# A change to a kernel

A Trainium2 kernel in raw Bass. Each change is traced through the code before it is run; then its result is given, and at the end why.

## The inputs

From the reference program:

~~~python
kernel_name = 'mk_gnn_resnorm_d4_gnn_r8_16e9f8'
~~~

The reference program's inputs, by name, type and shape:

~~~text
x: float32 [6250, 256]
src: int32 [100000]
dst: int32 [100000]
edge_attr3_1x1: float32 [100000, 1, 1]
edge_weight: float32 [100000]
L0_gnn_W1: float32 [256, 256]
L0_gnn_att_src1: float32 [4, 64]
L0_gnn_att_dst1: float32 [4, 64]
L0_gnn_b1: float32 [256]
L0_gnn_W2: float32 [256, 256]
L0_gnn_att_src2: float32 [4, 64]
L0_gnn_att_dst2: float32 [4, 64]
L0_gnn_b2: float32 [256]
L1_gnn_W1_rel: float32 [256, 256]
L1_gnn_b1: float32 [256]
L1_gnn_W1_root: float32 [256, 256]
L1_gnn_W2_rel: float32 [256, 256]
L1_gnn_b2: float32 [256]
L1_gnn_W2_root: float32 [256, 256]
L1_gnn_W3_rel: float32 [256, 256]
L1_gnn_b3: float32 [256]
L1_gnn_W3_root: float32 [256, 256]
L2_gnn_w1: float32 [256, 256]
L2_gnn_gamma1: float32 [256]
L2_gnn_beta1: float32 [256]
L2_gnn_w2: float32 [256, 256]
L2_gnn_eps_weight: float32 [1]
L2_gnn_gamma_h: float32 [256]
L2_gnn_beta_h: float32 [256]
L3_gnn_W: float32 [256, 256]
L3_gnn_w_att_src: float32 [1, 4, 64]
L3_gnn_w_att_dst: float32 [1, 4, 64]
~~~

## The kernel

This version passes the check below. Parts that the changes do not touch are left out, as marked.

~~~python
from contextlib import ExitStack
import concourse.bass as bass
from concourse import mybir
P = 128
N = 6250
E = 100000
D = 256
H = 4
C = D // H
NT = -(-N // P)
NTP = NT + NT % 2
NP = NTP * P
SP_, SC = 125, 800
U = 8
SLOTS = 4
BY_GATHER = 2
FAR = 2.0 ** 100
NCH = -(-(E // P + 1 + NT) // (U * SLOTS)) * U * SLOTS
EP = NCH * P
RUN = NCH // 32
RL = RUN * P
LOW, HIGH = 128, NT
RW = 4
MSG_ONE = D
MSG_P = D + 1
MSG_M = D + 1 + H
MSGW = D + 1 + 2 * H
NEG = -1.0e30
NO_NODE = -1.0
SLOPE = 0.2
EPS = 1e-5
ALU = mybir.AluOpType
ACT = mybir.ActivationFunctionType
AX = mybir.AxisListType
F32 = mybir.dt.float32
BF16 = mybir.dt.bfloat16
U16 = mybir.dt.uint16
I32 = mybir.dt.int32
assert E == SP_ * SC and NCH % (U * SLOTS) == 0 and NCH * P >= E + NT * (P - 1)
class Steps:
    def __init__(self, eng, sem):
        self.eng, self.sem, self.n = eng, sem, 0
    def __call__(self, ins):
        ins.then_inc(self.sem, 1)
        self.n += 1
        self.eng.wait_ge(self.sem, self.n)
def repeat_inner(ap, n):
    return ap.unsqueeze(2).to_broadcast([ap.shape[0], ap.shape[1], n])
def by_chunk(heads):
    return heads[:].rearrange("p h c -> p c h")
def pipeline(eng, *parts, slots=2):
    lags = [lag for _, lag in parts]
    peel = -(-(max(lags) + slots) // slots) * slots
    def step(n, r):
        for body, lag in parts:
            if not isinstance(n, int):
                body(n - lag if lag else n, (r - lag) % slots, False)
            elif 0 <= n - lag < NTP:
                body(n - lag, (n - lag) % slots, n - lag < slots)
    for n in range(peel):
        step(n, n % slots)
# ... lines 62 to 64 left out
    for n in range(NTP // slots * slots, NTP + max(lags)):
        step(n, n % slots)
def before(t, n):
    return isinstance(t, int) and t < n
def repeat_outer(ap, n):
    return ap.unsqueeze(1).to_broadcast([ap.shape[0], n, ap.shape[1]])
class Mem:
    def __init__(self, nc, ctx, phase):
        self.nc, self.ctx, self.phase, self.sems = nc, ctx, phase, []
    def sb(self, name, shape, dt=F32):
        return self.ctx.enter_context(self.nc.sbuf_tensor(f"{self.phase}_{name}", shape, dt))
    def ps(self, name, shape, dt=F32):
        return self.ctx.enter_context(self.nc.psum_tensor(f"{self.phase}_{name}", shape, dt))
    def sem(self, name):
        if not self.sems:
            self.ctx.callback(self.clear)
        self.sems.append(self.nc.alloc_semaphore(f"{self.phase}_{name}"))
        return self.sems[-1]
    def clear(self):
        self.nc.clear_and_free_semaphores(self.sems)
        self.nc.all_engine_barrier()
def setup_phase(nc, k, src, dst, ew, dist, x, table_x):
    with ExitStack() as ctx:
# ... lines 88 to 91 left out
        after = m.sb("after", [P, SC], I32)
        falls = m.sb("falls", [P, SC])
        fall = m.sb("fall", [P, 1])
        fall_ps = m.ps("fall_ps", [P, 512])
        const_all, fall_made, fall_summed = m.sem("const_all"), m.sem("fall_made"), m.sem("fall_summed")
        edges_in = m.sem("edges_in")
# ... lines 98 to 119 left out
        def _(pool):
            st = Steps(pool, const)
            pool.iota(k.chunk_no[:], [[P * P, NQ]], base=0, channel_multiplier=P,
                      allow_small_or_imprecise_dtypes=True)
            pool.iota(k.iota[:], [[1, P]], base=0, channel_multiplier=0,
                      allow_small_or_imprecise_dtypes=True)
            st(pool.memset(k.ident[:], 0.0))
            st(pool.affine_select(out=k.ident[:], in_=k.ident[:], compare_op=ALU.not_equal, fill=1.0,
                                  base=0, pattern=[[-1, P]], channel_multiplier=1))
            pool.iota(k.partition[:], [[0, 1]], base=0, channel_multiplier=1,
                      allow_small_or_imprecise_dtypes=True)
            st(pool.memset(k.before[:], 1.0))
            st(pool.affine_select(out=k.before[:], in_=k.before[:], compare_op=ALU.is_ge, fill=0.0,
                                  base=-1, pattern=[[1, P]], channel_multiplier=-1))
            pool.memset(k.ones[:], 1.0).then_inc(const_all, 1)
# ... lines 135 to 149 left out
        def _(pe):
            pe.wait_ge(const_all, 1)
            pe.wait_ge(fall_made, 1)
            pe.matmul(fall_ps[0:1, 0:1], fall[0:SP_], k.ones[0:SP_, 0:1], start=True, stop=True).then_inc(fall_summed, 1)
NQ = NCH // P + 1
def tiles_of_chunks(dve, st, k, ends, chunk_at):
    st(dve.tensor_tensor(chunk_at[:], repeat_inner(k.chunk_no[:], NT), repeat_outer(ends[:, 0:NT], NQ), ALU.is_ge))
    st(dve.tensor_reduce(k.tile_of[:], chunk_at[:], AX.X, ALU.add))
    st(dve.tensor_scalar(k.tile_of[:], k.tile_of[:], float(NT - 1), None, op0=ALU.min))
    for n, step in enumerate((MSGW, 3 * 2 * H)):
        st(dve.tensor_scalar(chunk_at[:, :, 0], k.tile_of[:], float(step), None, op0=ALU.mult))
        st(dve.tensor_copy(k.tile_off_i[:, n, :], chunk_at[:, :, 0]))
def place_sorted_phase(nc, k, rec_in, rec_to):
    with ExitStack() as ctx:
# ... lines 164 to 182 left out
        valid = m.sb("valid", [P, NQ, P])
        total_ps = m.ps("total_ps", [P, 512])
        dv, counted, masked = m.sem("dve"), m.sem("counted"), m.sem("masked")
        zero_made, rec_stored, totals_made, totals_summed = (
# ... lines 187 to 190 left out
        S = slice(0, SP_)
        nf, rest = NCH // P, NCH % P
        @block.sync
        def _(sp):
            sp.dma_start(rec_in[0:E].rearrange("(p s) w -> p (s w)", p=SP_),
                         k.rec[S].rearrange("p a b -> p (a b)")).then_inc(rec_stored, 16)
            sp.wait_ge(zero_made, 1)
            sp.dma_start(rec_in[E:E + P], zero[:]).then_inc(rec_stored, 16)
            sp.wait_ge(struck, 2)
            by_rows = rec_to.rearrange("(c e) w -> c (e w)", e=P)
            sp.dma_start(by_rows[0:nf * P].rearrange("(q p) x -> p q x", p=P),
                         rec[:, 0:nf].rearrange("p q e w -> p q (e w)")).then_inc(stored, 16)
            sp.dma_start(by_rows[nf * P:NCH], rec[0:rest, nf].rearrange("p e w -> p (e w)")).then_inc(stored, 16)
            sp.wait_ge(stored, 32)
        @block.gpsimd
        def _(pool):
            pool.wait_ge(rec_stored, 32)
            pool.wait_ge(off_made, 1)
            for q in range(NQ):
                pool.indirect_dma_start(
                    out=rec[:, q].rearrange("p e w -> p (e w)"), out_offset=None, in_=rec_in,
                    in_offset=bass.IndirectOffsetOnAxis(ap=off_i[:, q:q + 1], axis=0)).then_inc(rec_loaded, 16)
        @block.tensor
        def _(pe):
            pe.wait_ge(totals_made, 1)
            pe.matmul(total_ps[:, 0:NT], k.ones[S, :], totals[S, :], start=True, stop=True).then_inc(totals_summed, 1)
        @block.vector
        def _(dve):
# ... lines 219 to 224 left out
            def find(t, s):
                dve.tensor_scalar(mask[S, s], key[S], k.iota[S, bass.ds(t, 1)], None, op0=ALU.is_equal).then_inc(masked, 1)
            def count(t, s):
                dve.wait_ge(masked, t + 1)
                dve.tensor_reduce(totals[S, bass.ds(t, 1)], mask[S, s], AX.X, ALU.add).then_inc(counted, 1)
# ... lines 230 to 254 left out
            st(dve.tensor_tensor(shift[:], shift[:], size[:], ALU.add))
            st(dve.tensor_tensor(chunk_at[:], repeat_inner(k.tile_of[:], NT), repeat_outer(k.iota[:, 0:NT], NQ), ALU.is_equal))
            for of_tile, of_chunk in ((shift, off), (real_end, left)):
                st(dve.tensor_tensor(picked[:], chunk_at[:], repeat_outer(of_tile[:], NQ), ALU.mult))
                st(dve.tensor_reduce(of_chunk[:], picked[:], AX.X, ALU.add))
            st(dve.tensor_tensor(off[:], off[:], k.chunk_no[:], ALU.add))
# ... lines 261 to 264 left out
            for rows, qs in ((slice(0, P), slice(0, nf)), (slice(0, rest), slice(nf, NQ))):
                n = qs.stop - qs.start
                here = rec[rows, qs]
                st(dve.tensor_tensor(valid[rows, qs], repeat_outer(k.iota[rows, :], n), repeat_inner(left[rows, qs], P), ALU.is_lt))
                st(dve.tensor_scalar(here[:, :, :, 1], here[:, :, :, 1], -NO_NODE, None, op0=ALU.add))
                for w in range(RW):
# ... lines 271 to 279 left out
        def _(sp):
            for n in range(2):
                sp.dma_start(tile_dram[n, 0:nf * P].rearrange("(q p) -> p q", p=P), k.tile_off_i[:, n, 0:nf],
                             allow_slow_non_contiguous=True).then_inc(stored, 16)
                sp.dma_start(tile_dram[n, nf * P:NCH].rearrange("(p q) -> p q", q=1),
                             k.tile_off_i[0:NCH - nf * P, n, nf:nf + 1]).then_inc(stored, 16)
            sp.wait_ge(stored, 64)
            for n, row in enumerate((k.tile_off, k.tile_off_a)):
                sp.dma_start(row[0:1, :], tile_dram[n:n + 1, :]).then_inc(stored, 16)
            sp.wait_ge(stored, 96)
def sort_phase(nc, k, name, buckets, high, rec_to):
    CB = 8
    with ExitStack() as ctx:
# ... lines 293 to 310 left out
        before_ps = m.ps("before_ps", [P, 512])
        total_ps = m.ps("total_ps", [P, 512])
        dv = m.sem(f"dve")
        in_loop = m.sem(f"bucket_steps")
# ... lines 315 to 322 left out
        S = slice(0, SP_)
        @block.sync
        def _(sp):
            if high:
                sp.wait_ge(pads_made, 1)
                sp.dma_start(rec_to.rearrange("(p q) w -> p (q w)", p=P),
                             pads[:].rearrange("p a b -> p (a b)")).then_inc(pads_stored, 16)
        @block.vector
        def _(dve):
# ... lines 332 to 336 left out
            if high:
                st(dve.tensor_scalar(pos[S], key_i[S], 7, None, op0=ALU.arith_shift_right))
            else:
                st(dve.tensor_scalar(pos[S], key_i[S], LOW - 1, None, op0=ALU.bitwise_and))
            st(dve.tensor_copy(key[S], pos[S]))
# ... lines 342 to 344 left out
            with dve.Fori(0, buckets) as b:
                dve.tensor_scalar(mask[S], key[S], k.iota[S, bass.ds(b, 1)], None,
                                  op0=ALU.is_equal).then_inc(in_loop, 1)
                dve.wait_ge(in_loop, b * 4 + 1)
# ... lines 349 to 368 left out
            with dve.Fori(0, buckets) as b:
                dve.tensor_scalar(count[S], key[S], k.iota[S, bass.ds(b, 1)], base[S, bass.ds(b, 1)],
                                  op0=ALU.is_equal, op1=ALU.mult).then_inc(in_loop2, 1)
                dve.wait_ge(in_loop2, b * 2 + 1)
# ... lines 373 to 377 left out
        def _(pe):
            pe.wait_ge(totals_made, 1)
            pe.matmul(before_ps[:, 0:buckets], k.before[S, :], totals[S, 0:buckets], start=True, stop=True)
            pe.matmul(total_ps[:, 0:buckets], k.ones[S, :], totals[S, 0:buckets], start=True,
                      stop=True).then_inc(base_ps_made, 1)
        @block.scalar
        def _(act):
            def fill(s, at):
                act.copy(pos_ring[S, s, :], pos[S, bass.ds(at, CB)])
                act.copy(rec_ring[S, s].rearrange("p a b -> p (a b)"),
                         k.rec[S].rearrange("p a b -> p (a b)")[:, bass.ds(at * RW, CB * RW)]).then_inc(ring_full, 1)
            act.wait_ge(pos_made, 1)
            for s in range(2):
                fill(s, s * CB)
            with act.Fori(1, SC // CB // 2) as i:
                for s in range(2):
                    act.wait_ge(scattered[s], i * (16 * CB))
                    fill(s, (i * 2 + s) * CB)
# ... lines 396 to 414 left out
            def _(sp):
                sp.dma_start(k.rec[0:SP_].rearrange("p a b -> p (a b)"),
                             rec_to.rearrange("(p s) w -> p (s w)", p=SP_)).then_inc(loaded, 16)
                sp.wait_ge(loaded, 16)
def edges_phase(nc, k, rec_hi, rec_rows, flags_dram):
    with ExitStack() as ctx:
# ... lines 421 to 429 left out
        row = m.sb("row", [1, 3, P])
        tp = [m.ps(f"tp{n}", [P, P]) for n in range(2)]
        rows_ps = m.ps("rows_ps", [P, 512])
        rec_ps = [m.ps(f"rec_ps{n}", [P, RW, P]) for n in range(2)]
        loaded, dv, stored = m.sem("loaded"), m.sem("dve"), m.sem("stored")
        rec_turned, rec_made = m.sem("rec_turned"), m.sem("rec_made")
# ... lines 436 to 443 left out
        def _(sp):
            by_rows = rec_hi.rearrange("(c e) w -> c (e w)", e=P)
            sp.dma_start(rec_rows[:, 0:nf].rearrange("p q e w -> p q (e w)"),
                         by_rows[0:nf * P].rearrange("(q p) x -> p q x", p=P)).then_inc(loaded, 16)
            sp.dma_start(rec_rows[0:rest, nf].rearrange("p e w -> p (e w)"), by_rows[nf * P:NCH]).then_inc(loaded, 16)
            sp.wait_ge(breaks_made, 1)
            sp.dma_start(flags_dram, breaks[:]).then_inc(stored, 16)
            sp.wait_ge(stored, 16)
        @block.vector
        def _(dve):
# ... lines 454 to 457 left out
            dve.wait_ge(rec_made, len(columns))
            dve.tensor_copy(dst4[:], repeat_outer(rec[:, 1, :], H)).then_inc(dst4_made, 1)
            st(dve.tensor_copy(k.src[:], rec[:, 0, :]))
            st(dve.tensor_scalar(low_i[:], k.src[:], 7, None, op0=ALU.arith_shift_right))
# ... lines 462 to 522 left out
def codes_phase(nc, k, rec, codes_dram):
    nf, rest = NCH // P, NCH % P
    with ExitStack() as ctx:
        m = Mem(nc, ctx, "codes")
        ints = m.sb("ints", [P, 2, nf + 1, P], I32)
        low = m.sb("low", [P, 2, nf + 1, P], I32)
        none = m.sb("none", [P, nf + 1, P])
        codes = m.sb("codes", [P, 3, nf + 1, P], BF16)
        dv, made, stored = m.sem("dve"), m.sem("made"), m.sem("stored")
        block = ctx.enter_context(nc.Block())
        @block.sync
        def _(sp):
            sp.wait_ge(made, 1)
            for n in range(3):
                row = codes_dram[n].rearrange("(c e) -> c e", e=P)
                sp.dma_start(row[0:nf * P].rearrange("(q p) e -> p q e", p=P), codes[:, n, 0:nf]).then_inc(stored, 16)
                sp.dma_start(row[nf * P:NCH], codes[0:rest, n, nf]).then_inc(stored, 16)
            sp.wait_ge(stored, 96)
        @block.vector
        def _(dve):
            st = Steps(dve, dv)
            for rows, qs in ((slice(0, P), slice(0, nf)), (slice(0, rest), slice(nf, nf + 1))):
                at = (rows, qs)
                st(dve.tensor_scalar(none[at], rec[rows, qs, :, 1], 0.0, float(8 * P), op0=ALU.is_lt, op1=ALU.mult))
                for n in range(2):
                    st(dve.tensor_scalar(rec[rows, qs, :, n], rec[rows, qs, :, n], 0.0, None, op0=ALU.max))
                    st(dve.tensor_copy(ints[rows, n, qs], rec[rows, qs, :, n]))
                    st(dve.tensor_scalar(low[rows, n, qs], ints[rows, n, qs], P - 1, None, op0=ALU.bitwise_and))
                st(dve.tensor_tensor(codes[rows, 0, qs], low[rows, 1, qs], none[at], ALU.add))
                st(dve.tensor_copy(codes[rows, 1, qs], low[rows, 0, qs]))
                st(dve.tensor_scalar(ints[rows, 0, qs], ints[rows, 0, qs], 7, None, op0=ALU.arith_shift_right))
                st(dve.tensor_copy(codes[rows, 2, qs], ints[rows, 0, qs]))
            dve.sem_inc(made, 1)
class Ring:
    def __init__(self, m):
        self.messages = m.sb("messages", [P, SLOTS, U, MSGW])
        self.index = m.sb("index", [P, SLOTS, U], I32)
        self.gathered = [m.sem(f"gathered{s}") for s in range(SLOTS)]
    def gather(self, pool, table, s):
        for j in range(U):
            pool.indirect_dma_start(
                out=self.messages[:, s, j, 0:D], out_offset=None, in_=table,
                in_offset=bass.IndirectOffsetOnAxis(ap=self.index[:, s, j:j + 1], axis=0),
            ).then_inc(self.gathered[s], 16)
def aggregate_phase(nc, k, name, table, acc, scale, head_scale, softmax, width, started=None):
    with ExitStack() as ctx:
        m = Mem(nc, ctx, name)
        slots = started or Ring(m)
        ring, index, gathered = slots.messages, slots.index, slots.gathered
        member = m.sb("member", [P, 2, U, P])
        sums = [m.ps(f"sums{j}", [P, 512]) for j in range(U)]
        turn = m.sem("gather_turn")
        index_ready = m.sem("index_ready")
        set_up = m.sem("set_up")
        prepared = m.sem("prepared")
        member_made = m.sem("member_made")
        chunk_summed = m.sem("chunk_summed")
        chunk_added = m.sem("chunk_added")
        half_cleared = m.sem("half_cleared")
        block = ctx.enter_context(nc.Block())
        half = NTP * MSGW // 2
        assert head_scale == (started is not None)
        units = NCH // U
        @block.gpsimd
        def _(pool):
            if started:
                pool.memset(acc[:, half:], 0.0).then_inc(half_cleared, 1)
            with pool.Fori(1 if started else 0, units // SLOTS) as i:
                for s in range(SLOTS):
                    pool.wait_ge(index_ready, i * SLOTS + s + 1)
                    pool.sem_inc(turn, 1)
                    slots.gather(pool, table, s)
        @block.scalar
        def _(act):
            def fill(s, u, index_too):
                if softmax:
                    ins = act.copy(ring[:, s, :, MSG_P:MSG_P + H],
                                   by_chunk(k.numer)[:, bass.ds(u * U, U), :])
                if width > MSG_M:
                    ins = act.copy(ring[:, s, :, MSG_M:MSG_M + H],
                                   by_chunk(k.first_max)[:, bass.ds(u * U, U), :])
                if index_too:
                    ins = act.copy(index[:, s, :], k.src[:, bass.ds(u * U, U)])
                ins.then_inc(index_ready, 1)
            act.wait_ge(set_up, 1)
            for s in range(SLOTS):
                fill(s, s, not started)
            with act.Fori(1, units // SLOTS) as i:
                for s in range(SLOTS):
                    act.wait_ge(chunk_summed, i * (SLOTS * U) + (s + 1 - SLOTS) * U)
                    fill(s, i * SLOTS + s, True)
        @block.vector
        def _(dve):
            def begin(i, s):
                u = i * SLOTS + s
                dve.wait_ge(index_ready, u + 1)
                dve.tensor_tensor(member[:, s % 2], repeat_outer(k.iota[:], U),
                                  repeat_inner(k.local[:, bass.ds(u * U, U)], P), ALU.is_equal).then_inc(member_made, 1)
            def take(i, s):
                dve.wait_ge(gathered[s], i * (16 * U) + 16 * U)
                msgs = ring[:, s, :, 0:D]
                if scale is None:
                    dve.sem_inc(prepared, 1)
                elif head_scale:
                    heads = msgs.rearrange("p j (h f) -> p j h f", h=H)
                    weights = by_chunk(scale)[:, bass.ds((i * SLOTS + s) * U, U), :]
                    dve.tensor_tensor(heads, heads, weights.unsqueeze(3).to_broadcast([P, U, H, C]),
                                      ALU.mult).then_inc(prepared, 1)
                else:
                    u = i * SLOTS + s
                    dve.tensor_tensor(msgs, msgs, repeat_inner(scale[:, bass.ds(u * U, U)], D),
                                      ALU.mult).then_inc(prepared, 1)
            def add(i, s):
                u = i * SLOTS + s
                offs = nc.values_load_multi_w_load_instructions(
                    k.tile_off[0:1, bass.ds(u * U, U)], engines=(mybir.EngineType.DVE,),
                    min_val=0, max_val=(NT - 1) * MSGW, skip_runtime_bounds_check_because="made so")[1]
                for j in range(U):
                    dve.wait_ge(chunk_summed, u * U + (j + 1))
                    dve.wait_ge(chunk_added, u * U + (j + 1))
                    at = acc[:, bass.ds(offs[j], width)]
                    dve.tensor_tensor(at, at, sums[j][:, 0:width], ALU.add).then_inc(chunk_added, 1)
            dve.memset(ring[:, :, :, MSG_ONE], 1.0).then_inc(set_up, 1)
            begin(0, 0)
            if started:
                take(0, 0)
                dve.memset(acc[:, 0:half], 0.0).then_inc(chunk_added, 1)
                dve.wait_ge(half_cleared, 1)
            else:
                dve.memset(acc, 0.0).then_inc(chunk_added, 1)
                take(0, 0)
            with dve.Fori(0, units // SLOTS - 1) as i:
                for s in range(SLOTS):
                    following = (i + (s + 1) // SLOTS, (s + 1) % SLOTS)
                    begin(*following)
                    take(*following)
                    add(i, s)
            last = units // SLOTS - 1
            for s in range(SLOTS):
                following = (last, s + 1) if s + 1 < SLOTS else None
                if following:
                    begin(*following)
                    take(*following)
                add(last, s)
        @block.tensor
        def _(pe):
            def sum_unit(i, s, first):
                u = i * SLOTS + s
                pe.wait_ge(member_made, u + 1)
                pe.wait_ge(prepared, u + 1)
                for j in range(U):
                    if not first:
                        pe.wait_ge(chunk_added, u * U + (j + 2 - U))
                    pe.matmul(sums[j][:, 0:width], member[:, s % 2, j, :], ring[:, s, j, 0:width],
                              start=True, stop=True).then_inc(chunk_summed, 1)
            for s in range(SLOTS):
                sum_unit(0, s, s == 0)
            with pe.Fori(1, units // SLOTS) as i:
                for s in range(SLOTS):
                    sum_unit(i, s, False)
def project_phase(nc, k, name, table_in, w, att_src, att_dst, table_h):
    WE = D + 2 * H
    with ExitStack() as ctx:
        m = Mem(nc, ctx, name)
        w_sb = m.sb("w", [P, 2, WE])
        att = m.sb("att", [P, 2, D])
        prod = m.sb("prod", [P, 2, D])
        xin = m.sb("xin", [P, 4, D])
        xt = m.sb("xt", [P, 2, D])
        h_out = m.sb("h_out", [P, 4, D])
        xt_ps = [m.ps(f"xt_ps{s}", [P, 512]) for s in range(2)]
        h_ps = [m.ps(f"h_ps{s}", [P, 512]) for s in range(2)]
        w_in, dv = m.sem("w_in"), m.sem("dve")
        w_ready = m.sem("w_ready")
        loaded = [m.sem(f"loaded{s}") for s in range(4)]
        stored = [m.sem(f"stored{s}") for s in range(4)]
        turned, xt_made, summed, h_made = m.sem("turned"), m.sem("xt_made"), m.sem("summed"), m.sem("h_made")
        block = ctx.enter_context(nc.Block())
        @block.sync
        def _(sp):
            for c in range(2):
                sp.dma_start(w_sb[:, c, 0:D], w[c * P:(c + 1) * P, :]).then_inc(w_in, 16)
            for n, a in enumerate((att_src, att_dst)):
                flat = a.rearrange("h c -> (h c)") if len(a.shape) == 2 else a.rearrange("a h c -> (a h c)")
                sp.dma_start(att[:, n, :], flat.partition_broadcast(P)).then_inc(w_in, 16)
            def load(t, s, first):
                if not first:
                    sp.wait_ge(turned, t - 3)
                sp.dma_start(xin[:, s, :], table_in[bass.ds(t * P, P), :]).then_inc(loaded[s], 16)
            pipeline(sp, (load, 0), slots=4)
        @block.tensor
        def _(pe):
            pe.wait_ge(w_ready, 1)
            def turn(t, s, first):
                pe.wait_ge(loaded[s], (t - s) * 4 + 16)
                if not before(t, 2):
                    pe.wait_ge(xt_made, t - 1)
                for c in range(2):
                    ins = pe.transpose(xt_ps[s % 2][:, c * P:(c + 1) * P], xin[:, s, c * P:(c + 1) * P], k.ident[:])
                ins.then_inc(turned, 1)
            def multiply(t, s, first):
                pe.wait_ge(xt_made, t + 1)
                if not before(t, 2):
                    pe.wait_ge(h_made, t - 1)
                for c in range(2):
                    ins = pe.matmul(h_ps[s % 2][:, 0:WE], xt[:, s % 2, c * P:(c + 1) * P], w_sb[:, c, :],
                                    start=(c == 0), stop=(c == 1))
                ins.then_inc(summed, 1)
            pipeline(pe, (turn, 0), (multiply, 1), slots=4)
        @block.scalar
        def _(act):
            def take(t, s, first):
                act.wait_ge(turned, t + 1)
                if not first:
                    act.wait_ge(summed, t - 1)
                act.copy(xt[:, s, :], xt_ps[s][:, 0:D]).then_inc(xt_made, 1)
            pipeline(act, (take, 0))
        @block.vector
# ... lines 741 to 749 left out
            def take(t, s, first):
                dve.wait_ge(summed, t + 1)
                if not first:
                    dve.wait_ge(stored[s], (t - s) * 4)
                dve.tensor_copy(k.att[:, bass.ds(t * 2 * H, 2 * H)], h_ps[s % 2][:, D:WE])
                dve.tensor_copy(h_out[:, s, :], h_ps[s % 2][:, 0:D]).then_inc(h_made, 1)
            pipeline(dve, (take, 0), slots=4)
        @block.gpsimd
        def _(pool):
            def store(t, s, first):
                pool.wait_ge(h_made, t + 1)
                pool.dma_start(table_h[bass.ds(t * P, P), :], h_out[:, s, :]).then_inc(stored[s], 16)
            pipeline(pool, (store, 0), slots=4)
            for s in range(4):
                pool.wait_ge(stored[s], (NTP + 3 - s) // 4 * 16)
def lookup_phase(nc, k, name, codes_dram, att_dram, z, z_self):
    NS = H * NT
    LP = U - BY_GATHER
    with ExitStack() as ctx:
# ... lines 769 to 780 left out
        dst_sum = m.sb("dst_sum", [P, 2, U, 2 * H])
        src_ps = [m.ps(f"src_ps{s}", [P, LP, 256]) for s in range(2)]
        dst_ps = [m.ps(f"dst_ps{s}", [P, 512]) for s in range(2)]
        dv, parts_made = m.sem("dve"), m.sem("parts_made")
        codes_in = [m.sem(f"codes_in{s}") for s in range(SLOTS)]
        gathered = [m.sem(f"gathered{s}") for s in range(SLOTS)]
        turn = m.sem("gather_turn")
        index_ready, att_stored = m.sem("index_ready"), m.sem("att_stored")
# ... lines 789 to 793 left out
        def _(sp):
            sp.dma_start(att_dram.rearrange("(p t) a -> p (t a)", p=P), k.att[:]).then_inc(att_stored, 16)
            def load(u, s, first):
                if not first:
                    sp.wait_ge(member_made, u + 1 - SLOTS)
                at = u * (U * P)
                sp.dma_start(dst_codes[:, s], codes_dram[0, bass.ds(at, U * P)].partition_broadcast(P)).then_inc(codes_in[s], 16)
                sp.dma_start(src_codes[:, s], codes_dram[1:3, bass.ds(at, LP * P)].partition_broadcast(P)).then_inc(codes_in[s], 16)
            for s in range(SLOTS):
                load(s, s, True)
# ... lines 804 to 807 left out
        def _(act):
            def fill(s, u):
                act.copy(index[:, s, :], k.att_row[:, bass.ds(u * U + LP, BY_GATHER)]).then_inc(index_ready, 1)
            for s in range(SLOTS):
                fill(s, s)
            with act.Fori(1, units // SLOTS) as i:
                for s in range(SLOTS):
                    act.wait_ge(taken, i * SLOTS + (s + 1 - SLOTS))
                    fill(s, i * SLOTS + s)
        @block.gpsimd
        def _(pool):
            pool.wait_ge(att_stored, 16)
            with pool.Fori(0, units // SLOTS) as i:
                for s in range(SLOTS):
                    pool.wait_ge(index_ready, i * SLOTS + s + 1)
                    pool.sem_inc(turn, 1)
                    for j in range(BY_GATHER):
                        pool.indirect_dma_start(
                            out=rows[:, s, j, :], out_offset=None, in_=att_dram,
                            in_offset=bass.IndirectOffsetOnAxis(ap=index[:, s, j:j + 1], axis=0),
                        ).then_inc(gathered[s], 16)
        @block.vector
        def _(dve):
            st = Steps(dve, dv)
            for h in range(H):
                ins = dve.tensor_scalar(other[:, h, :], k.iota[:, 0:NT], k.partition[:], None, op0=ALU.is_equal)
            st(ins)
            st(dve.tensor_scalar(other[:], other[:], -1.0, FAR, op0=ALU.add, op1=ALU.mult))
# ... lines 836 to 842 left out
            def prepare(i, r):
                s = r % 2
                dve.wait_ge(codes_in[r], i * 32 + 32)
                dve.tensor_scalar(dst_member[:, s], dst_codes[:, r], k.partition[:], None, op0=ALU.is_equal)
                dve.tensor_scalar(src_member[:, s], src_codes[:, r], k.partition[:], None,
                                  op0=ALU.is_equal).then_inc(member_made, 1)
            def pick(i, r):
# ... lines 850 to 856 left out
                dve.wait_ge(dst_summed, u + 1)
                if z_self is not None:
                    zs = by_chunk(z_self)[:, bass.ds(u * U, U), :]
                    dve.tensor_tensor(zs, dst[:, :, 0:H], dst[:, :, H:], ALU.add)
                dve.wait_ge(gathered[r], i * (16 * BY_GATHER) + 16 * BY_GATHER)
                dve.tensor_tensor(by_chunk(z)[:, bass.ds(u * U + LP, BY_GATHER), :], rows[:, r, :, 0:H],
                                  dst[:, LP:, H:], ALU.add)
                dve.wait_ge(reduced, u + 1)
                dve.tensor_tensor(by_chunk(z)[:, bass.ds(u * U, LP), :], picked[:, s], dst[:, 0:LP, H:],
                                  ALU.add).then_inc(taken, 1)
            prepare(0, 0)
# ... lines 868 to 877 left out
        def _(pe):
# ... lines 879 to 901 left out
            with pe.Fori(1, units // 2) as i:
                for s in range(2):
                    look(i, s, False)
def softmax_phase(nc, k, name, flags_dram, z, z_self, scaled, ring, table):
    with ExitStack() as ctx:
        m = Mem(nc, ctx, name)
        breaks = m.sb("breaks", [P, RL + 1])
        z_scan = m.sb("z_scan", [P, RL])
        self_scan = m.sb("self_scan", [P, RL]) if z_self is not None else None
        fwd = m.sb("fwd", [P, RL])
        back = m.sb("back", [P, RL])
        row = m.sb("row", [1, 2, P + 2])
        carry = m.sb("carry", [P, 2])
        tp = [m.ps(f"tp{n}", [P, P]) for n in range(4)]
        row_ps = m.ps("row_ps", [P, 512])
        flags_in, dv = m.sem("flags_in"), m.sem("dve")
        leaky_made, turned, taken_v, taken_a = m.sem("leaky_made"), m.sem("turned"), m.sem("taken_dve"), m.sem("taken_act")
# ... lines 919 to 921 left out
        block = ctx.enter_context(nc.Block())
        both = z_self is not None
        by_run = lambda t: t[:].rearrange("p h (r c) -> p c (h r)", c=RUN)
        @block.sync
        def _(sp):
            sp.dma_start(breaks[:], flags_dram).then_inc(flags_in, 16)
        @block.tensor
        def _(pe):
# ... lines 930 to 938 left out
            for n, (source, at) in enumerate(((fwd, RL - 1), (back, 0))):
                pe.wait_ge(last_made, n + 1)
                pe.transpose(row_ps[0:1, 0:P], source[:, at:at + 1], k.ident[:]).then_inc(row_made, 1)
                pe.wait_ge(row_carried, n + 1)
                pe.transpose(row_ps[:, 256 + n:257 + n], row[0:1, 1, 0:P], k.ident[0:1, 0:1]).then_inc(carry_made, 1)
# ... lines 944 to 957 left out
        def _(pool):
            for s in range(SLOTS):
                pool.wait_ge(index_ready, s + 1)
                ring.gather(pool, table, s)
        @block.scalar
        def _(act):
            for s in range(SLOTS):
                act.copy(ring.index[:, s, :], k.src[:, s * U:(s + 1) * U]).then_inc(index_ready, 1)
            for c in range(RUN):
                act.wait_ge(turned, per * c + 1)
                act.copy(z_scan[:, c * P:(c + 1) * P], tp[c % 2][:]).then_inc(taken_a, 1)
            for c in range(RUN):
                act.wait_ge(turned, per * (RUN + c) + 1)
                act.copy(by_run(k.numer)[:, c], tp[c % 2][:]).then_inc(taken_a, 1)
            act.wait_ge(numer_made, 1)
            act.activation(k.numer[:], k.numer[:], ACT.Exp).then_inc(numer_made, 1)
# ... lines 974 to 987 left out
            def scan_fwd(initial):
                return dve.tensor_tensor_scan(fwd[:], breaks[:, 0:RL], z_scan[:], initial, op0=ALU.add, op1=ALU.max)
            def scan_back(initial):
                return dve.tensor_tensor_scan(back[:, ::-1], breaks[:, 1:RL + 1][:, ::-1], fwd[:, ::-1], initial,
                                              op0=ALU.add, op1=ALU.max)
# ... lines 993 to 1028 left out
SEG = 10
assert NTP % SEG == 0
def attention_end_phase(nc, k, name, acc, table_h, own, bias, residual, table_out):
    with ExitStack() as ctx:
# ... lines 1033 to 1048 left out
        def rows(table, ts):
            return table[ts.start * P:ts.stop * P, :].rearrange("(t p) d -> p t d", p=P)
        def by_tile(ap):
            return ap.unsqueeze(1).to_broadcast([P, SEG, D])
        @block.sync
        def _(sp):
            if own:
                sp.dma_start(bias_sb[:], bias.partition_broadcast(P)).then_inc(small_in, 16)
            for n, s, ts in segs:
                if n >= 2:
                    sp.wait_ge(seg_made, n - 1)
                if own:
                    sp.dma_start(h_in[:, s], rows(table_h, ts)).then_inc(h_loaded[s], 16)
                if residual is not None:
                    sp.dma_start(x_in[:, s], rows(residual, ts)).then_inc(x_loaded[s], 16)
        @block.scalar
        def _(act):
            if own:
                act.wait_ge(numer_ready, 1)
                act.activation(zn[:], zn[:], ACT.Exp).then_inc(numer_made, 1)
            if residual is None:
                for n, s, ts in segs:
                    act.wait_ge(seg_made, n + 1)
                    act.activation(acc3[:, ts, 0:D], acc3[:, ts, 0:D], ACT.Relu).then_inc(relu_made, 1)
                    act.wait_ge(relu_made, n + 1)
                    act.dma_start(rows(table_out, ts), acc3[:, ts, 0:D]).then_inc(stored, 16)
                act.wait_ge(stored, 16 * len(segs))
# ... lines 1076 to 1090 left out
        def _(dve):
# ... lines 1092 to 1112 left out
            for n, s, ts in segs:
# ... lines 1114 to 1123 left out
                else:
                    dve.wait_ge(*((x_biased, n + 1) if own else (x_loaded[s], 16 * (n // 2 + 1))))
                    dve.tensor_tensor(here, here, x_in[:, s], ALU.add).then_inc(seg_made, 1)
def layernorm_phase(nc, k, name, acc, table_out, out, made_stats=None):
# ... lines 1128 to 1140 left out
        def _(act):
            act.wait_ge(var_made, 1)
            act.activation(var[:], var[:], ACT.Sqrt, bias=eps[:]).then_inc(root_made, 1)
# ... lines 1144 to 1183 left out
def graph_conv_phase(nc, k, name, acc, table_in, w_rel, w_root, bias, table_out, residual, row_stats):
    with ExitStack() as ctx:
# ... lines 1186 to 1206 left out
        def _(sp):
            for n, w in enumerate((w_rel, w_root)):
                for c in range(2):
                    sp.dma_start(w_sb[:, 2 * n + c, :], w[c * P:(c + 1) * P, :]).then_inc(w_in, 16)
            sp.dma_start(bias_sb[:], bias.partition_broadcast(P)).then_inc(w_in, 16)
            def load(t, s, first):
                if not first:
                    sp.wait_ge(turned, t - 3)
                sp.dma_start(xin[:, s, :], table_in[bass.ds(t * P, P), :]).then_inc(loaded[s], 16)
            pipeline(sp, (load, 0), slots=4)
        @block.scalar
        def _(act):
            def place(t, s, first):
                if not first:
                    act.wait_ge(turned, t - 1)
                act.copy(agg[:, s, :], acc[:, bass.ds(t * MSGW, D)]).then_inc(agg_made, 1)
            def take(t, s, first):
                act.wait_ge(turned, t + 1)
                if not first:
                    act.wait_ge(summed, t - 1)
                act.copy(inT[:, s, :], t_ps[s][:]).then_inc(inT_made, 1)
            def exp(t, s, first):
                act.wait_ge(low_made, t + 1)
                act.activation(low[:, s, :], low[:, s, :], ACT.Exp).then_inc(exp_made, 1)
# ... lines 1231 to 1234 left out
            def turn(t, s, first):
                pe.wait_ge(agg_made, t + 1)
                pe.wait_ge(loaded[s], (t - s) * 4 + 16)
                if not before(t, 2):
                    pe.wait_ge(inT_made, t - 1)
                for n, source in enumerate((agg[:, s % 2], xin[:, s])):
                    for c in range(2):
                        ins = pe.transpose(t_ps[s % 2][:, (2 * n + c) * P:(2 * n + c + 1) * P],
                                           source[:, c * P:(c + 1) * P], k.ident[:])
                ins.then_inc(turned, 1)
            def multiply(t, s, first):
                pe.wait_ge(inT_made, t + 1)
                if not before(t, 2):
                    pe.wait_ge(y_summed, t - 1)
                for n in range(4):
                    ins = pe.matmul(y_ps[s % 2][:, 0:D], inT[:, s % 2, n * P:(n + 1) * P], w_sb[:, n, :],
                                    start=(n == 0), stop=(n == 3))
                ins.then_inc(summed, 1)
# ... lines 1253 to 1256 left out
            def start(t, s, first):
                b = s % 2
                dve.wait_ge(summed, t + 1)
                if not before(t, 2):
                    dve.wait_ge(y_made, t - 1)
                dve.tensor_tensor(y[:, b, :], y_ps[b][:, 0:D], bias_sb[:], ALU.add).then_inc(y_summed, 1)
                dve.wait_ge(y_summed, t + 1)
                dve.tensor_scalar(low[:, b, :], y[:, b, :], 0.0, None, op0=ALU.min).then_inc(low_made, 1)
# ... lines 1265 to 1280 left out
            def stat(t, s, first):
                dve.wait_ge(y_made, t + 1)
                dve.bn_stats(row_stats[:].rearrange("p t s -> p (t s)")[:, bass.ds(t * 6, 6)], acc[:, bass.ds(t * MSGW, D)])
# ... lines 1284 to 1287 left out
                def store(t, s, first):
                    pool.wait_ge(y_made, t + 1)
                    pool.dma_start(table_out[bass.ds(t * P, P), :], y_out[:, s, :]).then_inc(stored[s], 16)
# ... lines 1291 to 1294 left out
                def load_res(t, s, first):
                    if not first:
                        pool.wait_ge(y_made, t - 3)
                    pool.dma_start(res[:, s, :], residual[bass.ds(t * P, P), :]).then_inc(res_loaded[s], 16)
                pipeline(pool, (load_res, 0), slots=4)
def batch_norm_layer_phase(nc, k, name, acc, table_in, w1, gamma1, beta1, w2, eps_weight, gamma_h, beta_h, norm_dram, row_stats):
    NB = 512
    blocks = [(b, min(NB, NP - b)) for b in range(0, NP, NB)]
    with ExitStack() as ctx:
# ... lines 1304 to 1317 left out
        scale = m.sb("scale", [P, 2])
# ... lines 1319 to 1322 left out
        ps = [m.ps(f"ps{n}", [P, 512]) for n in range(6)]
# ... lines 1324 to 1345 left out
            def load(t, s, first):
                if not first:
                    sp.wait_ge(y_made, t - 3)
                sp.dma_start(xin[:, s, :], table_in[bass.ds(t * P, P), :]).then_inc(loaded[s], 16)
# ... lines 1350 to 1355 left out
            def load2(t, s, first):
                if not first:
                    sp.wait_ge(done2, t - 3)
                sp.dma_start(xin[:, s, :], table_in[bass.ds(t * P, P), :]).then_inc(loaded2[s], 16)
            pipeline(sp, (load2, 0), slots=4)
        @block.tensor
        def _(pe):
# ... lines 1363 to 1369 left out
            pe.wait_ge(deg_root, 1)
            pe.transpose(ps[2][:, 0:P], deg[:], k.ident[:]).then_inc(deg_turned, 1)
            pe.wait_ge(wT_made, 1)
            pe.wait_ge(degT_made, 1)
            def turn(t, s, first):
                pe.wait_ge(y_made, t + 1)
                if not first:
                    pe.wait_ge(yT_made, t - 1)
                for c in range(2):
                    ins = pe.transpose(ps[s][:, c * P:(c + 1) * P], yin[:, s, c * P:(c + 1) * P], k.ident[:])
                ins.then_inc(turned, 1)
            def multiply(t, s, first):
                pe.wait_ge(yT_made, t + 1)
                if not first:
                    pe.wait_ge(z_made, t - 1)
                for o in range(2):
                    for c in range(2):
                        ins = pe.matmul(ps[2 + s][:, o * P:(o + 1) * P], wT[:, 0, c, o * P:(o + 1) * P],
                                        yT[:, s, c * P:(c + 1) * P], start=(c == 0), stop=(c == 1))
                ins.then_inc(summed, 1)
# ... lines 1390 to 1401 left out
            def back(t, s, first):
                pe.wait_ge(yT_made, t + NTP + 1)
                if not first:
                    pe.wait_ge(done2, t - 1)
                for c in range(2):
                    ins = pe.transpose(ps[s][:, c * P:(c + 1) * P], yT[:, s, c * P:(c + 1) * P], k.ident[:])
                ins.then_inc(turned2, 1)
            pipeline(pe, (back, 0))
        @block.scalar
        def _(act):
            act.wait_ge(deg_made, 1)
            act.activation(deg[:, 0:NTP], deg[:, 0:NTP], ACT.Sqrt).then_inc(deg_made, 1)
            def tile(t, s, first):
                act.wait_ge(turned, t + 1)
                if not first:
                    act.wait_ge(summed, t - 1)
                act.copy(yT[:, s, :], ps[s][:, 0:D]).then_inc(yT_made, 1)
            pipeline(act, (tile, 0))
            def root_of_var(n):
                act.wait_ge(var_made, n + 1)
                act.activation(root[:], mv[:, :, 1], ACT.Sqrt, bias=eps[:]).then_inc(root_made, 1)
                act.wait_ge(scale_made, n + 1)
# ... lines 1424 to 1430 left out
            def out_tile(t, s, first):
                if first:
                    act.wait_ge(summed, NTP)
                else:
                    act.wait_ge(turned2, t - 1)
                for o in range(2):
                    ins = act.activation(yT[:, s, o * P:(o + 1) * P], zT[:, o, bass.ds(t * P, P)], ACT.Relu,
                                         bias=bias[:, o:o + 1], scale=scale[:, o:o + 1])
                ins.then_inc(yT_made, 1)
            pipeline(act, (out_tile, 0))
        @block.vector
        def _(dve):
# ... lines 1443 to 1449 left out
            dve.wait_ge(deg_turned, 1)
            dve.tensor_copy(degT[:], ps[2][:, 0:P]).then_inc(degT_made, 1)
            dve.wait_ge(w_turned, 1)
            for n in range(2):
# ... lines 1454 to 1456 left out
            def tile(t, s, first):
                dve.wait_ge(loaded[s], (t - s) * 4 + 16)
                if not before(t, 2):
                    dve.wait_ge(turned, t - 1)
                dve.scalar_tensor_tensor(yin[:, s % 2, :], xin[:, s, :], eps_w[:], acc[:, bass.ds(t * MSGW, D)],
                                         op0=ALU.mult, op1=ALU.add).then_inc(y_made, 1)
            def take(t, s, first):
                dve.wait_ge(summed, t + 1)
                dve.tensor_copy(zT[:, :, bass.ds(t * P, P)], ps[2 + s % 2][:, 0:D].rearrange("p (c n) -> p c n", c=2)).then_inc(z_made, 1)
            def stat_tile(t, s, first):
                w = max(0, min(P, N - t * P)) if isinstance(t, int) else P
                if w:
                    dve.wait_ge(z_made, t + 1)
                    for o in range(2):
                        dve.bn_stats(tile_stats[:, o, bass.ds(t * 6, 6)], zT[:, o, bass.ds(t * P, w)]).then_inc(stats_made, 1)
            pipeline(dve, (tile, 0), (take, 2), (stat_tile, 3), slots=4)
            dve.wait_ge(stats_made, 2 * NT)
            def stat(n, stats):
                for o in range(2):
                    st(dve.bn_aggr(mv[:, o, :], stats[:, o]))
                dve.sem_inc(var_made, 1)
                dve.wait_ge(root_made, n + 1)
                st(dve.reciprocal(root[:], root[:]))
                st(dve.tensor_tensor(scale[:], root[:], cols[:, 2 * n, :], ALU.mult))
                st(dve.tensor_tensor(bias[:], mv[:, :, 0], scale[:], ALU.mult))
                st(dve.tensor_tensor(bias[:], cols[:, 2 * n + 1, :], bias[:], ALU.subtract))
                dve.sem_inc(scale_made, 1)
# ... lines 1484 to 1495 left out
            def out_tile(t, s, first):
                dve.wait_ge(turned2, t + 1)
                dve.wait_ge(loaded2[s], (t - s) * 4 + 16)
                dve.scalar_tensor_tensor(acc[:, bass.ds(t * MSGW, D)], xin[:, s, :], 2.0, ps[s % 2][:, 0:D],
                                         op0=ALU.mult, op1=ALU.add).then_inc(done2, 1)
            def stat_rows(t, s, first):
                dve.wait_ge(done2, t + 1)
                dve.bn_stats(row_stats[:].rearrange("p t s -> p (t s)")[:, bass.ds(t * 6, 6)], acc[:, bass.ds(t * MSGW, D)])
# ... lines 1504 to 1506 left out
def build_program(nc, a, out):
    k = Shared()
    def dram(name, shape, dt=F32):
        return nc.dram_tensor(name, shape, dt).ap()
# ... lines 1511 to 1518 left out
        k.iota = m.sb("iota", [P, P])
        k.ident = m.sb("ident", [P, P])
        k.before = m.sb("before", [P, P])
# ... lines 1522 to 1562 left out
        def with_acc(name, body):
            with ExitStack() as ac:
                body(Mem(nc, ac, name).sb("acc", [P, NTP * MSGW])[:])
# ... lines 1566 to 1575 left out
                def rest(acc):
                    aggregate_phase(nc, k, f"{name}a", table_h, acc, k.numer if own else k.first_max, True, True,
                                    MSGW if own else MSG_M, ring)
                    attention_end_phase(nc, k, f"{name}e", acc, table_h, own, bias, residual, table_out)
                    if residual is not None:
                        layernorm_phase(nc, k, f"{name}n", acc, normed_to, last)
# ... lines 1582 to 1585 left out
        def conv(name, table_in, w_rel, w_root, bias, table_out, residual):
            def rest(acc):
                aggregate_phase(nc, k, f"{name}a", table_in, acc, None, False, False, D)
                graph_conv_phase(nc, k, f"{name}c", acc, table_in, w_rel, w_root, bias, table_out, residual, row_stats)
                if residual is not None:
                    layernorm_phase(nc, k, f"{name}n", acc, table_0, None, row_stats)
            with_acc(name, rest)
# ... lines 1593 to 1595 left out
        def batch(acc):
            aggregate_phase(nc, k, "l2a", table_0, acc, k.weight, False, False, MSG_P)
            batch_norm_layer_phase(nc, k, "l2b", acc, table_0, g2["w1"], g2["gamma1"], g2["beta1"], g2["w2"],
                                   g2["eps_weight"], g2["gamma_h"], g2["beta_h"], norm_dram, row_stats)
            layernorm_phase(nc, k, "l2n", acc, table_1, None, row_stats)
        with_acc("l2", batch)
        attention_layer("l3", table_1, g3["W"], g3["w_att_src"], g3["w_att_dst"], None, False, table_1, None, None, out)
def kernel(**inputs):
# ... lines 1604 to 1608 left out
    for name, value in inputs.items():
        arrays[name] = np.ascontiguousarray(value)
        args[name] = nc.dram_tensor(name, arrays[name].shape, mybir.dt.from_np(arrays[name].dtype),
                                    kind="ExternalInput").ap()
    out = nc.dram_tensor("out", (N, D), F32, kind="ExternalOutput").ap()
# ... lines 1614 to 1616 left out
~~~

## The check

Each version is built for the chip and then run in the instruction-level simulator with its race detector on. The run must end, and the outputs must be finite and agree with the reference within bounds. A version can fail by a data race, a semaphore race, a deadlock, NaN or inf, wrong values, a read of memory that it has not written, or a refusal by the build. The simulator fills memory that was never written with NaN and refuses most reads of bytes that still belong to an earlier tile. The race detector takes semaphore waits and drains, with what follows from them, as order. Queue order serves between TensorE's matmuls and transposes, except in the row-tile case below; on another engine it does not order a compute instruction's write after an earlier compute instruction's read, whatever the distance. It also counts as data races, when nothing orders them, two engines on one PSUM bank and 32-partition quadrant, reads included; two matmuls from different row tiles of one tiling mode into one bank and quadrant; and two Pool instructions in which different Q7 cores both read or both write the same 16 partitions, the cores being counted from each operand's start partition. A wait on an engine's compute instruction covers its earlier compute instructions. Most reads of SBUF or PSUM bytes last written under another tensor's name are refused, padding included.

## Change 1, to the kernel above

~~~diff
--- before.py
+++ after.py
@@ -13,6 +13,7 @@
 SP_, SC = 125, 800
 U = 8
 SLOTS = 4
+SUMS = 4
 BY_GATHER = 2
 FAR = 2.0 ** 100
 NCH = -(-(E // P + 1 + NT) // (U * SLOTS)) * U * SLOTS
@@ -570,7 +571,12 @@
         slots = started or Ring(m)
         ring, index, gathered = slots.messages, slots.index, slots.gathered
         member = m.sb("member", [P, 2, U, P])
-        sums = [m.ps(f"sums{j}", [P, 512]) for j in range(U)]
+        sums = [m.ps(f"sums{j}", [P, 512]) for j in range(SUMS)]
+        wide = H if head_scale else 1
+        operands = m.ps("operands", [P, 512])
+        iota_ps = operands[:, 0:P]
+        scale_ps = operands[:, P:P + U * wide]
+        iota_made, scale_here = m.sem("iota_made"), m.sem("scale_here")
         turn = m.sem("gather_turn")
         index_ready = m.sem("index_ready")
         set_up = m.sem("set_up")
@@ -616,22 +622,29 @@
             def begin(i, s):
                 u = i * SLOTS + s
                 dve.wait_ge(index_ready, u + 1)
-                dve.tensor_tensor(member[:, s % 2], repeat_outer(k.iota[:], U),
+                dve.tensor_tensor(member[:, s % 2], repeat_outer(iota_ps, U),
                                   repeat_inner(k.local[:, bass.ds(u * U, U)], P), ALU.is_equal).then_inc(member_made, 1)
             def take(i, s):
-                dve.wait_ge(gathered[s], i * (16 * U) + 16 * U)
+                u = i * SLOTS + s
                 msgs = ring[:, s, :, 0:D]
-                if scale is None:
+                if scale is not None and not before(u, 1):
+                    dve.wait_ge(prepared, u)
+                if head_scale:
+                    dve.tensor_copy(scale_ps.rearrange("p (c h) -> p c h", h=H),
+                                    by_chunk(scale)[:, bass.ds(u * U, U), :]).then_inc(scale_here, 1)
+                    dve.wait_ge(gathered[s], i * (16 * U) + 16 * U)
+                    dve.wait_ge(scale_here, u + 1)
+                    heads = msgs.rearrange("p j (h f) -> p j h f", h=H)
+                    weights = scale_ps.rearrange("p (c h) -> p c h", h=H).unsqueeze(3).to_broadcast([P, U, H, C])
+                    dve.tensor_tensor(heads, heads, weights, ALU.mult).then_inc(prepared, 1)
+                elif scale is not None:
+                    dve.tensor_copy(scale_ps, scale[:, bass.ds(u * U, U)]).then_inc(scale_here, 1)
+                    dve.wait_ge(gathered[s], i * (16 * U) + 16 * U)
+                    dve.wait_ge(scale_here, u + 1)
+                    dve.tensor_tensor(msgs, msgs, repeat_inner(scale_ps, D), ALU.mult).then_inc(prepared, 1)
+                else:
+                    dve.wait_ge(gathered[s], i * (16 * U) + 16 * U)
                     dve.sem_inc(prepared, 1)
-                elif head_scale:
-                    heads = msgs.rearrange("p j (h f) -> p j h f", h=H)
-                    weights = by_chunk(scale)[:, bass.ds((i * SLOTS + s) * U, U), :]
-                    dve.tensor_tensor(heads, heads, weights.unsqueeze(3).to_broadcast([P, U, H, C]),
-                                      ALU.mult).then_inc(prepared, 1)
-                else:
-                    u = i * SLOTS + s
-                    dve.tensor_tensor(msgs, msgs, repeat_inner(scale[:, bass.ds(u * U, U)], D),
-                                      ALU.mult).then_inc(prepared, 1)
             def add(i, s):
                 u = i * SLOTS + s
                 offs = nc.values_load_multi_w_load_instructions(
@@ -641,8 +654,10 @@
                     dve.wait_ge(chunk_summed, u * U + (j + 1))
                     dve.wait_ge(chunk_added, u * U + (j + 1))
                     at = acc[:, bass.ds(offs[j], width)]
-                    dve.tensor_tensor(at, at, sums[j][:, 0:width], ALU.add).then_inc(chunk_added, 1)
+                    dve.tensor_tensor(at, at, sums[j % SUMS][:, 0:width], ALU.add).then_inc(chunk_added, 1)
             dve.memset(ring[:, :, :, MSG_ONE], 1.0).then_inc(set_up, 1)
+            dve.tensor_copy(iota_ps, k.iota[:]).then_inc(iota_made, 1)
+            dve.wait_ge(iota_made, 1)
             begin(0, 0)
             if started:
                 take(0, 0)
@@ -671,9 +686,9 @@
                 pe.wait_ge(member_made, u + 1)
                 pe.wait_ge(prepared, u + 1)
                 for j in range(U):
-                    if not first:
-                        pe.wait_ge(chunk_added, u * U + (j + 2 - U))
-                    pe.matmul(sums[j][:, 0:width], member[:, s % 2, j, :], ring[:, s, j, 0:width],
+                    if not first or j >= SUMS:
+                        pe.wait_ge(chunk_added, u * U + (j + 2 - SUMS))
+                    pe.matmul(sums[j % SUMS][:, 0:width], member[:, s % 2, j, :], ring[:, s, j, 0:width],
                               start=True, stop=True).then_inc(chunk_summed, 1)
             for s in range(SLOTS):
                 sum_unit(0, s, s == 0)
~~~

### Trace

**Step 1, the hunks in order.**
- Constants: `SUMS = 4` is new.
- PSUM and semaphores in `aggregate_phase`: `sums` falls from 8 tensors to 4. `operands` [128, 512] is new, with views `iota_ps` (columns 0–127) and `scale_ps` (from column 128, `U * wide` wide). `iota_made` and `scale_here` are new semaphores.
- `begin`: the iota input comes from `iota_ps`.
- `take`: the scale is copied to `scale_ps`, with waits on `prepared` and `scale_here`; the `gathered` wait moves below the copy.
- `add`: reads `sums[j % SUMS]`.
- DVE prologue: a copy of `k.iota` to `iota_ps`, then a wait.
- `sum_unit`: bank `j % SUMS`, with a new condition and threshold.

**Step 2, PSUM space and shapes.** `[P, 512]` in F32 is 2 KiB per partition, one bank. The phase formerly took 8 banks and now takes 4 + 1 = 5, so it fits. With `head_scale`, `scale_ps` is columns 128–159; otherwise it is 128–135. The widest matmul output is `MSGW` = 256 + 1 + 8 = 265 columns, inside one bank. Every tensor here is F32, which satisfies the 4-byte write rule for PSUM.

**Step 3, operand legality on DVE.** The Trainium skill's PSUM page allows a VectorE instruction only one tensor input from PSUM. `begin` reads `iota_ps` (PSUM) and `k.local` (SBUF). The head multiply reads `heads` (SBUF) and `weights` (PSUM). The plain multiply reads `msgs` (SBUF) and `scale_ps` (PSUM). `add` reads `at` (SBUF) and `sums` (PSUM). Each has one. Shapes: `weights` goes [P, 32] → [P, 8, 4] → [P, 8, 4, 64], matching `heads`. `repeat_inner(scale_ps, D)` gives [P, 8, 256], matching `msgs`. `repeat_outer(iota_ps, U)` gives [P, 8, 128], matching `member`. The copy's sides are both [P, 8, 4], or both [P, 8].

**Step 4, iota_ps.** Is it written before its first read? `dve.tensor_copy(iota_ps, k.iota[:]).then_inc(iota_made, 1)` is followed by `dve.wait_ge(iota_made, 1)` and then `begin(0, 0)`. The written range is exactly the range read, under the same tensor, and nothing rewrites it. `k.iota` was made in an earlier phase and is only read here.

**Step 5, scale_ps, read after write.** For unit u the copy increments `scale_here`, whose value is then u + 1, and `dve.wait_ge(scale_here, u + 1)` precedes the multiply. Unit 0 waits for 1, unit 50 for 51, unit 103 for 104. All increments come from one queue, one per unit. Closed.

**Step 6, scale_ps, write after read.** The copy of unit u overwrites what the multiply of unit u − 1 read, and queue order on DVE does not order this. `if scale is not None and not before(u, 1): dve.wait_ge(prepared, u)` stands ahead. The multiply of unit u − 1 carries the increment to `prepared` = u. At u = 0, `take(0, 0)` has an integer u, so the wait is skipped, and no earlier reader exists. In the loop at i = 0, s = 0, the following unit is (0, 1): u = 1, wait 1, met by `take(0, 0)`. At s = 3 the following unit is (i + 1, 0), so u = 4(i + 1), met by the multiply of unit 4i + 3. In the tail, last = 25 and u = 101 to 103 as integers; `before` is false and the wait is kept. Each is met by an increment earlier in the same queue, so none blocks.

**Step 7, the moved gathered wait.** Does the copy above it touch gathered bytes? It reads `scale` (`k.numer`, `k.first_max` or `k.weight`) and writes PSUM; the ring is not touched. The multiply on `msgs` still follows `dve.wait_ge(gathered[s], i * (16 * U) + 16 * U)`. The scale tensors are only read in this phase, by DVE and by ScalarE in `fill`. In the printed code their writers belong to earlier phases, whose `Mem.clear` ends with `all_engine_barrier`. With `scale is None`, the wait precedes `sem_inc(prepared, 1)` as before.

**Step 8, the bank rotation.** Let chunk n = 8u + j. Since 8 is a multiple of 4, `j % SUMS` equals n mod 4. Matmul n overwrites what add n − 4 reads. `chunk_added` is 1 after the acc memset, and n' + 2 after add n'. The required value is (n − 4) + 2 = n − 2, and the code waits for `u * U + (j + 2 - SUMS)` = n − 2. First unit: j = 0 to 3 need no wait; j = 4 waits for 2 (add 0 done), and j = 7 waits for 5 (add 3 done). Unit 1, j = 0 waits for 6, which is add 4, the last reader of bank 0. Unit 50, j = 5: n = 405, wait 403, add 401 done. Last, n = 831: wait 829, add 827 done. `if not first or j >= SUMS` covers the first unit's second half.

**Step 9, add's side.** `dve.wait_ge(chunk_summed, u * U + (j + 1))` holds add n until matmul n is complete. PE cannot enter that bank again until add n has raised `chunk_added`. PE and DVE therefore never overlap on a `sums` bank, and `operands` is touched by DVE alone. Each matmul has `start=True` alone in its bank, so accumulate bits do no harm.

**Step 10, does the tighter ring deadlock?** Previously PE could finish all of unit u ahead of `add(u)`; now it stops at j = 4 until add 8u is done. DVE runs `begin(u+1)`, `take(u+1)`, then `add(u)`. Does either of the first two need unit u's later matmuls? `begin(u+1)` needs `index_ready` ≥ u + 2. ScalarE's fill for unit u + 1 waits for `chunk_summed` ≥ 8(u − 2), the end of unit u − 3, which `add(u-1)` already waited past. `take(u+1)` needs the gather of that unit, which Pool issues after the same `index_ready`. Neither depends on unit u's matmuls. At u = 0, PE does four matmuls and waits; DVE takes unit 1, runs add 0, and PE goes on. In the tail, `add(103)` runs with no following unit: matmul 824 waits for 822 (add 820), then the two sides alternate. No cycle.

**Step 11, member reuse.** `begin(u+1)` rewrites half (u + 1) % 2, last read by unit u − 1. `add(u-1)` waited for `chunk_summed` ≥ 8u before it. Closed.

**Step 12, unseen lines.** The left-out parts of `softmax_phase` and `build_program` bear on ring start-up and scale preparation. They are unchanged by this diff and nothing is concluded from them.

**Step 13, weighing.** No fault was found. The riskiest new access is the overwrite of `scale_ps` while the previous multiply may be reading; `dve.wait_ge(prepared, u)` closes it. The next is PE's return to a bank after four chunks, closed by the n − 2 threshold. The forecast is that the version passes.

Verdict before the run: it passes the check (chance of passing: 93 in 100).

### Result

The version passed the check. It also gave the right result on a Trainium2 chip.

## Why change 1 passed

A near version failed with a data race:

~~~text
PsumBankConflict: PSUM bank conflict (core 0): DVE READ(l0aa_sums6) and the earlier Activation WRITE(l0aa_sums6) both use PSUM bank 6, partitions 0-31, and nothing orders them: the earlier instruction is Activation instruction #223 and engine DVE is only synchronized with Activation instructions through #214.
Prior Instruction I-3248 : ACT TensorCopy out=[dt.float32@l0aa_sums6_set+368:[[512, 128], [1, 32]]] in=[dt.float32@k_numer_set+24:[[3328, 128], [1, 8], [832, 4]]]  update:S[l0aa_index_ready]++1
[cut]
~~~

From that version to this one:

~~~diff
--- before.py
+++ after.py
@@ -14,4 +14,5 @@
 U = 8
 SLOTS = 4
+SUMS = 4
 BY_GATHER = 2
 FAR = 2.0 ** 100
@@ -571,9 +572,10 @@
         ring, index, gathered = slots.messages, slots.index, slots.gathered
         member = m.sb("member", [P, 2, U, P])
-        sums = [m.ps(f"sums{j}", [P, 512]) for j in range(U)]
+        sums = [m.ps(f"sums{j}", [P, 512]) for j in range(SUMS)]
         wide = H if head_scale else 1
-        scale_ps = [sums[U - 2][:, 272 + s * 32:272 + s * 32 + U * wide] for s in range(SLOTS)]
-        iota_ps = sums[U - 1][:, 384:384 + P]
-        iota_made = m.sem("iota_made")
+        operands = m.ps("operands", [P, 512])
+        iota_ps = operands[:, 0:P]
+        scale_ps = operands[:, P:P + U * wide]
+        iota_made, scale_here = m.sem("iota_made"), m.sem("scale_here")
         turn = m.sem("gather_turn")
         index_ready = m.sem("index_ready")
@@ -606,9 +608,4 @@
                     ins = act.copy(ring[:, s, :, MSG_M:MSG_M + H],
                                    by_chunk(k.first_max)[:, bass.ds(u * U, U), :])
-                if head_scale:
-                    ins = act.copy(scale_ps[s].rearrange("p (c h) -> p c h", h=H),
-                                   by_chunk(scale)[:, bass.ds(u * U, U), :])
-                elif scale is not None:
-                    ins = act.copy(scale_ps[s], scale[:, bass.ds(u * U, U)])
                 if index_too:
                     ins = act.copy(index[:, s, :], k.src[:, bass.ds(u * U, U)])
@@ -629,16 +626,24 @@
                                   repeat_inner(k.local[:, bass.ds(u * U, U)], P), ALU.is_equal).then_inc(member_made, 1)
             def take(i, s):
-                dve.wait_ge(gathered[s], i * (16 * U) + 16 * U)
+                u = i * SLOTS + s
                 msgs = ring[:, s, :, 0:D]
-                if scale is None:
+                if scale is not None and not before(u, 1):
+                    dve.wait_ge(prepared, u)
+                if head_scale:
+                    dve.tensor_copy(scale_ps.rearrange("p (c h) -> p c h", h=H),
+                                    by_chunk(scale)[:, bass.ds(u * U, U), :]).then_inc(scale_here, 1)
+                    dve.wait_ge(gathered[s], i * (16 * U) + 16 * U)
+                    dve.wait_ge(scale_here, u + 1)
+                    heads = msgs.rearrange("p j (h f) -> p j h f", h=H)
+                    weights = scale_ps.rearrange("p (c h) -> p c h", h=H).unsqueeze(3).to_broadcast([P, U, H, C])
+                    dve.tensor_tensor(heads, heads, weights, ALU.mult).then_inc(prepared, 1)
+                elif scale is not None:
+                    dve.tensor_copy(scale_ps, scale[:, bass.ds(u * U, U)]).then_inc(scale_here, 1)
+                    dve.wait_ge(gathered[s], i * (16 * U) + 16 * U)
+                    dve.wait_ge(scale_here, u + 1)
+                    dve.tensor_tensor(msgs, msgs, repeat_inner(scale_ps, D), ALU.mult).then_inc(prepared, 1)
+                else:
+                    dve.wait_ge(gathered[s], i * (16 * U) + 16 * U)
                     dve.sem_inc(prepared, 1)
-                elif head_scale:
-                    heads = msgs.rearrange("p j (h f) -> p j h f", h=H)
-                    weights = scale_ps[s].rearrange("p (c h) -> p c h", h=H)
-                    dve.tensor_tensor(heads, heads, weights.unsqueeze(3).to_broadcast([P, U, H, C]),
-                                      ALU.mult).then_inc(prepared, 1)
-                else:
-                    dve.tensor_tensor(msgs, msgs, repeat_inner(scale_ps[s], D),
-                                      ALU.mult).then_inc(prepared, 1)
             def add(i, s):
                 u = i * SLOTS + s
@@ -650,5 +655,5 @@
                     dve.wait_ge(chunk_added, u * U + (j + 1))
                     at = acc[:, bass.ds(offs[j], width)]
-                    dve.tensor_tensor(at, at, sums[j][:, 0:width], ALU.add).then_inc(chunk_added, 1)
+                    dve.tensor_tensor(at, at, sums[j % SUMS][:, 0:width], ALU.add).then_inc(chunk_added, 1)
             dve.memset(ring[:, :, :, MSG_ONE], 1.0).then_inc(set_up, 1)
             dve.tensor_copy(iota_ps, k.iota[:]).then_inc(iota_made, 1)
@@ -682,7 +687,7 @@
                 pe.wait_ge(prepared, u + 1)
                 for j in range(U):
-                    if not first:
-                        pe.wait_ge(chunk_added, u * U + (j + 2 - U))
-                    pe.matmul(sums[j][:, 0:width], member[:, s % 2, j, :], ring[:, s, j, 0:width],
+                    if not first or j >= SUMS:
+                        pe.wait_ge(chunk_added, u * U + (j + 2 - SUMS))
+                    pe.matmul(sums[j % SUMS][:, 0:width], member[:, s % 2, j, :], ring[:, s, j, 0:width],
                               start=True, stop=True).then_inc(chunk_summed, 1)
             for s in range(SLOTS):
~~~

The easiest place to break is PSUM sharing between engines. In the near version `scale_ps` lay inside `sums[U - 2]`, so bank 6 held both the totals that PE writes and the scales that Activation wrote in `fill`. The message names Activation's write at `l0aa_sums6_set+368`. Since 368 = 272 + 3·32, and the source offset `+24` is 3·8, this is the prologue fill of slot 3. DVE was synchronized with Activation only through #214, while the write is #223. The instruction of DVE's read is not shown. If each prologue fill makes three copies (`width` of `MSGW`), #214 is the last copy of slot 0's fill, which is all that the `index_ready` wait in `begin(0, 0)` covers. The read is then likely the multiply in `take(0, 0)`, because `add(0, 0)` comes after `begin(0, 1)`, which waits for slot 1's fill too.

The rule comes from the message and the PSUM skill page: two engines on one bank and quadrant need an order, even at disjoint columns or for reads.

Here `operands` is a tensor of its own, and `dve.tensor_copy(scale_ps, ...)`, or its head form, runs on DVE, so no other engine touches that bank. Within DVE, `dve.wait_ge(prepared, u)` orders the overwrite after the previous multiply, and `dve.wait_ge(scale_here, u + 1)` orders the read after the copy. The eight `sums` tensors took all eight banks; `SUMS = 4` frees four, and `operands` takes one of them. Matmul n then waits for `chunk_added` = n − 2, which is add n − 4, the last reader of its bank.

The trace in hindsight. The forecast was right. Steps 6, 8 and 9 decided it: the `prepared` wait before each scale copy, the n − 2 threshold on four banks, and DVE as the only engine on `operands`. Recounted: 104 units, 832 chunks, last = 25, matmul 405 waits for 403, matmul 831 waits for 829. One sentence of step 10 is too broad: with a started ring, the gathers of units 0 to 3 are issued in `softmax_phase`, not after this phase's `index_ready`. They do not depend on this phase's matmuls either, so its conclusion stands. The pass bears out the deadlock question of step 10 in the simulator and in the chip run. Step 12 set the left-out lines aside, and no other step leaned on them. Step 7's earlier writers of the scale lie partly in left-out code, but the barrier in `Mem.clear` is printed.

To carry over. When operands move into PSUM beside accumulators, list which engines touch each bank, not which columns. When a ring of banks shrinks, recompute the reuse wait, including the first unit's second half.
